# A change to a kernel

A Trainium2 kernel in Tile for eight cores. Each change is traced through the code before it is run; then its result is given, and at the end why.

## The inputs

From the reference program:

~~~python
kernel_name = 'mk_adj_ffn_d2_adj_256_c34b57'
~~~

The reference program's inputs, by name, type and shape, before any split over the cores:

~~~text
x: bfloat16 [3327, 256]
adj: bfloat16 [3327, 3327]
L0_gnn_W: bfloat16 [256, 256]
L0_ffn_Wg: bfloat16 [8, 256]
L0_ffn_bg: bfloat16 [8]
L0_ffn_W1: bfloat16 [8, 1024, 256]
L0_ffn_b1: bfloat16 [8, 1024]
L0_ffn_W2: bfloat16 [8, 256, 1024]
L0_ffn_b2: bfloat16 [8, 256]
L1_gnn_W: bfloat16 [256, 256]
L1_gnn_b: bfloat16 [256]
L1_ffn_ln_w: bfloat16 [256]
L1_ffn_ln_b: bfloat16 [256]
L1_ffn_W: bfloat16 [256, 256]
L1_ffn_b: bfloat16 [256]
~~~

## The kernel

This version passes the check below.

~~~python
import concourse.bass as bass
import concourse.tile as tile
from concourse import mybir
from concourse.masks import make_identity
ACT = mybir.ActivationFunctionType
ALU = mybir.AluOpType
AX = mybir.AxisListType
BF = mybir.dt.bfloat16
HF = mybir.dt.float16
F32 = mybir.dt.float32
I32 = mybir.dt.int32
N = 3327
NP = 3328
PAD = 3224
L = 416
T = 832
Q = 104
KT = 26
EPS = 1e-5
RG = [list(range(8))]
MAGIC = 1594964096.0
K1 = -2.253598286535116
K0 = 2.2827170399537615
def input_shard_spec():
    c = ("core_a", "core_b", "hbm")
    return {"L0_ffn_W1": (c, None, None), "L0_ffn_W2": (c, None, None)}
def kernel(tc, ins, outs):
    nc = tc.nc
    V, S_, G_, PE = nc.vector, nc.scalar, nc.gpsimd, nc.tensor
    out = outs[0]
    pid = nc.partition_id()
    off = pid * Q
    off3 = nc.s_assert_within(off + 3 * T - (pid + 1) // 8, 0, N - Q, skip_runtime_bounds_check_because="pid < 8")
    def mm(o, l, r, start, stop):
        PE.matmul(o, l, r, start=start, stop=stop, skip_group_check=True)
    def allgather(dst, src, pattern, **sizes):
        with tc.collective(replica_groups=RG, shared_outs=[dst], sems=1) as cc:
            inc = cc.remote_dma_broadcast_einops(
                dst, src, remote_sem=cc.sems[0], repeat=pattern, sizes=sizes or None)
            cc.wait_inc(cc.sems[0], inc, acquire=[dst])
    def rsqrt(pool, o, x, shape, name):
        y = pool.tile(shape, F32, name=name + "y")
        z = pool.tile(shape, F32, name=name + "z")
        V.tensor_scalar(y[:].bitcast(I32), x.bitcast(I32), -0.5, MAGIC, ALU.mult, ALU.add)
        V.tensor_tensor(z[:], y[:], y[:], ALU.mult)
        V.tensor_tensor(z[:], z[:], x, ALU.mult)
        V.scalar_tensor_tensor(z[:], z[:], K1, z[:], ALU.add, ALU.mult)
        V.scalar_tensor_tensor(o, z[:], K0, y[:], ALU.add, ALU.mult)
    with tc.sbuf_pool(name="const", bufs=1) as C:
        ib = C.tile([128, 128], BF, name="ib")
        make_identity(nc, ib[:])
        ih = C.tile([128, 128], HF, name="ih")
        V.tensor_copy(ih[:], ib[:])
        i01 = C.tile([128, 128], HF, name="i01")
        V.tensor_scalar(i01[:], ib[:], 0.01, None, ALU.mult)
        if32 = C.tile([128, 128], F32, name="if32")
        V.tensor_copy(if32[:], ib[:])
        oneb = C.tile([1, 128], BF, name="oneb")
        V.memset(oneb[:], 1.0)
        xl = C.tile([Q, 4, 256], BF, name="xl")
        x = ins["x"]
        AP_ = tc.sbuf_pool(name="apool", bufs=1)
        A_pool = AP_.__enter__()
        A = A_pool.tile([Q, 4, NP], BF, name="A")
        adj = ins["adj"]
        for t in range(4):
            o = off + t * T if t < 3 else off3
            nc.sync.dma_start(out=A[:, t, 0:PAD], in_=adj[bass.ds(o, Q), 0:PAD])
            nc.sync.dma_start(out=A[:, t, PAD + 1:NP], in_=adj[bass.ds(o, Q), PAD:N])
            V.memset(A[:, t, PAD:PAD + 1], 0.0)
            S_.dma_start(out=xl[:, t, :], in_=x[bass.ds(o, Q), :])
        WP_ = tc.sbuf_pool(name="wraw", bufs=1)
        WP = WP_.__enter__()
        w1s = WP.tile([128, 8, 256], BF, name="w1s")
        w2s = WP.tile([128, 2, 1024], BF, name="w2s")
        S_.dma_start(out=w1s[:], in_=ins["L0_ffn_W1"][0].rearrange("(b p) d -> p b d", p=128))
        S_.dma_start(out=w2s[:], in_=ins["L0_ffn_W2"][0].rearrange("(b p) d -> p b d", p=128))
        wsm = {}
        for nm in ("L0_gnn_W", "L1_gnn_W", "L1_ffn_W"):
            wsm[nm] = WP.tile([128, 2, 256], BF, name=nm + "s")
            G_.dma_start(out=wsm[nm][:], in_=ins[nm].rearrange("(b p) d -> p b d", p=128))
        wg = WP.tile([8, 256], BF, name="wg")
        G_.dma_start(out=wg[:], in_=ins["L0_ffn_Wg"][:, :])
        bg = C.tile([1, 8], BF, name="bg")
        G_.dma_start(out=bg[:], in_=ins["L0_ffn_bg"][None, :])
        b1s = WP.tile([64, 128], BF, name="b1s")
        G_.dma_start(out=b1s[:], in_=ins["L0_ffn_b1"].rearrange("e (b p) -> (e b) p", p=128))
        b2 = C.tile([8, 256], BF, name="b2")
        G_.dma_start(out=b2[:], in_=ins["L0_ffn_b2"][:, :])
        vec = WP.tile([128, 2, 2], BF, name="vec")
        G_.dma_start(out=vec[:, 0, :], in_=ins["L1_gnn_b"].rearrange("(h p) -> p h", p=128))
        G_.dma_start(out=vec[:, 1, :], in_=ins["L1_ffn_ln_b"].rearrange("(h p) -> p h", p=128))
        fb = C.tile([1, 256], BF, name="fb")
        G_.dma_start(out=fb[:], in_=ins["L1_ffn_b"][None, :])
        lnw = WP.tile([128, 256], BF, name="lnw")
        G_.dma_start(out=lnw[:], in_=ins["L1_ffn_ln_w"][None, :].broadcast_to([128, 256]))
        mrow = WP.tile([1, NP], F32, name="mrow")
        G_.memset(mrow[:], 1.0)
        G_.memset(mrow[:, PAD:PAD + 1], 0.0)
        mdram = nc.dram_tensor("mask_dram", [NP], F32)
        G_.dma_start(out=mdram[None, :], in_=mrow[:])
        mask = C.tile([Q, 4], F32, name="mask")
        nc.sync.dma_start(out=mask[:], in_=mdram[:].rearrange("(t c) -> t c", t=4)[:, bass.ds(off, Q)].rearrange("t q -> q t"))
        WA = C.tile([128, 8, 4096], BF, name="WA")
        wown = WP.tile([128, 4096], BF, name="wown")
        w0T = C.tile([128, 2, 256], BF, name="w0T")
        w1gT = C.tile([128, 2, 256], BF, name="w1gT")
        wfT = WP.tile([128, 2, 256], BF, name="wfT")
        wpT = C.tile([128, 2, 256], HF, name="wpT")
        wgT = C.tile([128, 2, 8], BF, name="wgT")
        b1 = C.tile([128, 64], F32, name="b1")
        cB = C.tile([128, 256], F32, name="cB")
        bcol = C.tile([128, 2], F32, name="bcol")
        V.tensor_copy(bcol[:], vec[:, 0, :])
        AT = C.tile([128, KT, L], BF, name="AT")
        G = C.tile([128, KT, 258], HF, name="G")
        with tc.psum_pool(name="psT", bufs=3) as PT, tc.psum_pool(name="psM", bufs=1) as PM:
            for i in range(4):
                pt = PT.tile([128, 8, 128], BF, name="pt", tag="pt")
                for j in range(8):
                    b = (i % 2) * 8 + j
                    if i < 2:
                        PE.transpose(pt[:, j, :], w1s[:, j, i * 128:(i + 1) * 128], ib[:])
                    else:
                        PE.transpose(pt[:, j, :], w2s[:, b % 2, (b // 2) * 128:(b // 2 + 1) * 128], ib[:])
                (V.tensor_copy if i % 2 else S_.copy)(
                    wown[:, i * 1024:(i + 1) * 1024], pt[:].rearrange("p a b -> p (a b)"))
            allgather(WA[:], wown[:], "R p f -> S p R f")
            deg = C.tile([Q, 4], F32, name="deg")
            junk = WP.tile([Q, NP], BF, name="junk")
            for t in range(4):
                av = A[:, t, :].rearrange("q (p k) -> q k p", k=KT)
                for g, (k0, k1) in enumerate(((0, 9), (9, 18), (18, 26))):
                    pt = PT.tile([128, 9, Q], BF, name="pa", tag="pt")
                    for k in range(k0, k1):
                        PE.transpose(pt[:, k - k0, :], av[:, k], ib[:Q, :Q])
                    eng = V.tensor_copy if (g + t) % 2 else S_.copy
                    eng(AT[:, k0:k1, t * Q:(t + 1) * Q], pt[:, :k1 - k0, :])
                if t % 2:
                    V.tensor_reduce(deg[:, t:t + 1], A[:, t, :], AX.X, ALU.add)
                else:
                    S_.activation(junk[:], A[:, t, :], ACT.Copy, accum_out=deg[:, t:t + 1])
            def tr4(dst, src, idt, dt):
                pt = PT.tile([128, 2, 2, 128], dt, name="pw", tag="pt")
                for kh in range(2):
                    for ob in range(2):
                        PE.transpose(pt[:, kh, ob, :], src[:, ob, kh * 128:(kh + 1) * 128], idt)
                V.tensor_copy(dst[:].rearrange("p k f -> p (k f)"), pt[:].rearrange("p a b c -> p (a b c)"))
            tr4(w0T, wsm["L0_gnn_W"], ib[:], BF)
            tr4(w1gT, wsm["L1_gnn_W"], ib[:], BF)
            tr4(wfT, wsm["L1_ffn_W"], ib[:], BF)
            wps = WP.tile([128, 2, 256], F32, name="wps")
            wph = WP.tile([128, 2, 256], HF, name="wph")
            rm = WP.tile([128, 2], F32, name="rm")
            for h in range(2):
                V.tensor_tensor(wps[:, h, :], wsm["L1_ffn_W"][:, h, :], lnw[:], ALU.mult)
            V.tensor_reduce(rm[:], wps[:], AX.X, ALU.add)
            V.tensor_scalar(rm[:], rm[:], 1.0 / 256, None, ALU.mult)
            for h in range(2):
                V.tensor_scalar(wph[:, h, :], wps[:, h, :], rm[:, h:h + 1], None, ALU.subtract)
            tr4(wpT, wph, ih[:], HF)
            pt = PT.tile([128, 2, 32], BF, name="pg", tag="pt")
            for kh in range(2):
                PE.transpose(pt[:, kh, 0:8], wg[:, kh * 128:(kh + 1) * 128], ib[:8, :8])
            V.tensor_copy(wgT[:], pt[:, :, 0:8])
            pt = PT.tile([128, 64], BF, name="pb", tag="pt")
            PE.transpose(pt[:], b1s[:], ib[:64, :64])
            V.tensor_copy(b1[:], pt[:])
            pc = PM.tile([128, 256], F32, name="pc", tag="pc")
            for kh in range(2):
                mm(pc[:], vec[:, 1, kh:kh + 1].broadcast_to([128, 128]), wfT[:, kh, :], kh == 0, False)
            mm(pc[:], oneb[:, :], fb[:, :], False, True)
            V.tensor_copy(cB[:], pc[:])
            dinv = C.tile([Q, 4], F32, name="dinv")
            V.tensor_scalar(deg[:], deg[:], 1.0, None, ALU.add)
            rsqrt(C, dinv[:], deg[:], [Q, 4], "dg")
            mv = C.tile([Q, 4, 2], F32, name="mv")
            st = C.tile([Q, 4, 6], F32, name="st")
            rs = C.tile([Q, 4], F32, name="rs")
            ve = C.tile([Q, 4], F32, name="ve")
            def ln_stats(src):
                for t in range(4):
                    V.bn_stats(st[:, t, :], src[:, t, :])
                    V.bn_aggr(mv[:, t, :], st[:, t, :])
                V.tensor_scalar(ve[:], mv[:, :, 1], EPS, None, ALU.add)
                rsqrt(C, rs[:], ve[:], [Q, 4], "ln")
            Sl = C.tile([Q, 4, 258], HF, name="Sl")
            ln_stats(xl)
            rd = C.tile([Q, 4], F32, name="rd")
            V.tensor_tensor(rd[:], rs[:], dinv[:], ALU.mult)
            for t in range(4):
                V.tensor_scalar(Sl[:, t, 0:256], xl[:, t, :], mv[:, t, 0:1], rd[:, t:t + 1], ALU.subtract, ALU.mult)
            V.tensor_copy(Sl[:, :, 256], dinv[:])
            V.tensor_copy(Sl[:, :, 257], dinv[:])
            def share(width):
                with tc.collective(replica_groups=RG, shared_outs=[G[:]], sems=1) as cc:
                    inc = 0
                    for t in range(4):
                        inc += cc.remote_dma_broadcast_einops(
                            G[32 * t:32 * t + 32, :, 0:width], Sl[:, t, 0:width], remote_sem=cc.sems[0],
                            repeat="R (a b) f -> S (R a) b f", sizes=dict(a=4))
                    cc.wait_inc(cc.sems[0], inc, acquire=[G[:]])
            share(258)
        WP_.__exit__(None, None, None)
        AP_.__exit__(None, None, None)
        x1 = C.tile([Q, 4, 256], F32, name="x1")
        yt = C.tile([128, 2, 440], HF, name="yt")
        V.memset(yt[:, :, 416:440], 0.0)
        def aggregate(PS):
            ys = [PS.tile([128, L], F32, name=f"y{h}", tag=f"y{h}") for h in range(2)]
            for h in range(2):
                hs = slice(h * 128, h * 128 + 128)
                for k in range(KT):
                    mm(ys[h][:], G[:, k, hs], AT[:, k, :], k == 0, False)
                for t in range(4):
                    mm(ys[h][:, t * Q:(t + 1) * Q], Sl[:, t, hs], ih[:Q, :Q], False, t == 3)
            V.tensor_copy(yt[:, 0, 0:L], ys[0][:])
            S_.copy(yt[:, 1, 0:L], ys[1][:])
        srow = C.tile([1, 440], HF, name="srow")
        V.memset(srow[:], 0.0)
        lT = C.tile([128, 2, 440], HF, name="lT")
        V.memset(lT[:, :, 416:440], 0.0)
        comb = C.tile([Q, 4, 8], F32, name="comb")
        lh = C.tile([Q, 4, 256], HF, name="lh")
        with tc.psum_pool(name="psA", bufs=1) as PS, tc.psum_pool(name="psB", bufs=2) as PB, \
                tc.sbuf_pool(name="tmpA", bufs=2) as TP:
            aggregate(PS)
            for t in range(4):
                p = PB.tile([128, 256], F32, name="p", tag="p")
                for kh in range(2):
                    mm(p[:], yt[:, kh, t * Q:t * Q + 128], w0T[:, kh, :], kh == 0, kh == 1)
                r = TP.tile([Q, 256], F32, name="r")
                S_.activation(r[:], p[:Q, :], ACT.Relu, scale=dinv[:, t:t + 1])
                V.tensor_tensor(x1[:, t, :], r[:], xl[:, t, :], ALU.add)
            ps = PS.tile([1, L], F32, name="ps")
            for k in range(KT):
                mm(ps[:], G[:, k, 256:257], AT[:, k, :], k == 0, False)
            for t in range(4):
                mm(ps[:, t * Q:(t + 1) * Q], Sl[:, t, 256:257], ih[:Q, :Q], False, t == 3)
            V.tensor_copy(srow[:, 0:L], ps[:])
            def transpose_rows(src, dst):
                for t in range(4):
                    pt = PB.tile([128, 2, Q], HF, name="ptr", tag="p")
                    for kh in range(2):
                        PE.transpose(pt[:, kh, :], src[:, t, kh * 128:(kh + 1) * 128], ih[:Q, :Q])
                    V.tensor_copy(dst[:, :, t * Q:(t + 1) * Q], pt[:])
            ln_stats(x1)
            for t in range(4):
                V.tensor_scalar(lh[:, t, :], x1[:, t, :], mv[:, t, 0:1], rs[:, t:t + 1], ALU.subtract, ALU.mult)
            transpose_rows(lh, lT)
            gs = C.tile([Q, 4, 8], F32, name="gs")
            for t in range(4):
                p = PB.tile([128, 256], F32, name="pg2", tag="p")
                for kh in range(2):
                    mm(p[:, 0:8], lT[:, kh, t * Q:t * Q + 128], wgT[:, kh, :], kh == 0, False)
                mm(p[:, 0:8], oneb[:, :], bg[:, :], False, True)
                V.tensor_copy(gs[:, t, :], p[:Q, 0:8])
            m8 = C.tile([Q, 4, 8], F32, name="m8")
            for t in range(4):
                V.max(m8[:, t, :], gs[:, t, :])
            df = C.tile([Q, 4], F32, name="df")
            V.tensor_tensor(df[:], m8[:, :, 1], m8[:, :, 0], ALU.subtract)
            th = C.tile([Q, 4], F32, name="th")
            S_.activation(th[:], df[:], ACT.Tanh, scale=0.5)
            g1 = C.tile([Q, 4], F32, name="g1")
            g2 = C.tile([Q, 4], F32, name="g2")
            V.tensor_scalar(g2[:], th[:], 0.5, 0.5, ALU.mult, ALU.add)
            V.tensor_scalar(g1[:], th[:], -0.5, 0.5, ALU.mult, ALU.add)
            c2 = C.tile([Q, 4, 8], F32, name="c2")
            for t in range(4):
                V.tensor_scalar(comb[:, t, :], gs[:, t, :], m8[:, t, 0:1], g1[:, t:t + 1], ALU.is_equal, ALU.mult)
                V.tensor_scalar(c2[:, t, :], gs[:, t, :], m8[:, t, 1:2], g2[:, t:t + 1], ALU.is_equal, ALU.mult)
            V.tensor_tensor(comb[:], comb[:], c2[:], ALU.add)
            ch = C.tile([Q, 4, 8], HF, name="ch")
            V.tensor_copy(ch[:], comb[:])
            chT = C.tile([8, 440], HF, name="chT")
            V.memset(chT[:], 0.0)
            pt = PB.tile([128, 4, Q], HF, name="pct", tag="p")
            for t in range(4):
                PE.transpose(pt[:8, t, :], ch[:, t, :], ih[:Q, :Q])
            V.tensor_copy(chT[:, 0:L], pt[:8].rearrange("p t q -> p (t q)"))
            for t in range(4):
                p = PB.tile([128, 256], F32, name="pb2", tag="p")
                mm(p[:], chT[:, t * Q:t * Q + 128], b2[:, :], True, True)
                V.tensor_tensor(x1[:, t, :], p[:Q, :], x1[:, t, :], ALU.add)
        hbuf = [C.tile([128, 440], HF, name=f"hb{i}") for i in range(4)]
        for hbt in hbuf:
            V.memset(hbt[:, 416:440], 0.0)
        with tc.psum_pool(name="psH", bufs=3) as PH, tc.psum_pool(name="psY", bufs=2) as PY:
            for e in range(8):
                y = [PY.tile([128, 2, 256], F32, name=f"ye{i}", tag=f"ye{i}") for i in range(2)]
                for hb in range(8):
                    ph = PH.tile([128, L], F32, name="ph", tag="ph")
                    for kh in range(2):
                        c0 = kh * 1024 + hb * 128
                        mm(ph[:], WA[:, e, c0:c0 + 128], lT[:, kh, 0:L], kh == 0, kh == 1)
                    hcur = hbuf[hb % 4]
                    bc = b1[:, e * 8 + hb:e * 8 + hb + 1]
                    if hb % 2:
                        V.tensor_scalar(hcur[:, 0:L], ph[:], bc, 0.0, ALU.add, ALU.max)
                    else:
                        S_.activation(hcur[:, 0:L], ph[:], ACT.Relu, bias=bc)
                    w2 = WA[:, e, 2048 + hb * 256:2048 + (hb + 1) * 256]
                    for t in range(4):
                        mm(y[t // 2][:, t % 2, :], hcur[:, t * Q:t * Q + 128], w2,
                           hb == 0 and t % 2 == 0, hb == 7)
                for t in range(4):
                    V.scalar_tensor_tensor(x1[:, t, :], y[t // 2][:Q, t % 2, :], comb[:, t, e:e + 1],
                                           x1[:, t, :], ALU.mult, ALU.add)
        istdB = C.tile([128, 256], F32, name="istdB")
        qrow = C.tile([1, 256], HF, name="qrow")
        wS = C.tile([128, 2, 256], HF, name="wS")
        with tc.psum_pool(name="psA2", bufs=1) as PS, tc.psum_pool(name="psB2", bufs=2) as PB:
            ln_stats(x1)
            V.tensor_tensor(rs[:], rs[:], mask[:], ALU.mult)
            dg = C.tile([Q, 4], F32, name="dg1")
            V.tensor_scalar(dg[:], deg[:], 0.0, None, ALU.is_gt)
            V.tensor_tensor(dinv[:], dinv[:], dg[:], ALU.mult)
            V.tensor_tensor(rd[:], rs[:], dinv[:], ALU.mult)
            for t in range(4):
                V.tensor_scalar(Sl[:, t, 0:256], x1[:, t, :], mv[:, t, 0:1], rd[:, t:t + 1], ALU.subtract, ALU.mult)
            share(256)
            for t in range(4):
                V.tensor_scalar(lh[:, t, :], x1[:, t, :], mv[:, t, 0:1], rs[:, t:t + 1], ALU.subtract, ALU.mult)
            for t in range(4):
                pt = PB.tile([128, 2, Q], HF, name="ptr2", tag="p")
                for kh in range(2):
                    PE.transpose(pt[:, kh, :], lh[:, t, kh * 128:(kh + 1) * 128], ih[:Q, :Q])
                V.tensor_copy(lT[:, :, t * Q:(t + 1) * Q], pt[:])
            zst = C.tile([128, 2, 6], F32, name="zst")
            zmv = C.tile([128, 2, 2], F32, name="zmv")
            for h in range(2):
                zt = PS.tile([128, L], F32, name=f"zt{h}", tag=f"zt{h}")
                for kh in range(2):
                    mm(zt[:], w1gT[:, kh, h * 128:(h + 1) * 128], lT[:, kh, 0:L], kh == 0, kh == 1)
                V.bn_stats(zst[:, h, :], zt[:])
                V.bn_aggr(zmv[:, h, :], zst[:, h, :])
            zall = C.tile([128, 8, 4], F32, name="zall")
            allgather(zall[:], zmv[:].rearrange("p a b -> p (a b)"), "R p f -> S p R f")
            zv = zall[:].rearrange("p r (h s) -> p h s r", s=2)
            e2 = C.tile([128, 2, 8], F32, name="e2")
            sm = C.tile([128, 2], F32, name="sm")
            sq = C.tile([128, 2], F32, name="sq")
            vr = C.tile([128, 2], F32, name="vr")
            V.tensor_tensor(e2[:], zv[:, :, 0, :], zv[:, :, 0, :], ALU.mult)
            V.tensor_tensor(e2[:], e2[:], zv[:, :, 1, :], ALU.add)
            V.tensor_reduce(sm[:], zv[:, :, 0, :], AX.X, ALU.add)
            V.tensor_reduce(sq[:], e2[:], AX.X, ALU.add)
            V.tensor_scalar(sm[:], sm[:], float(L) / N, None, ALU.mult)
            V.tensor_tensor(vr[:], sm[:], sm[:], ALU.mult)
            V.tensor_scalar(vr[:], vr[:], -float(N) / (N - 1), None, ALU.mult)
            V.scalar_tensor_tensor(vr[:], sq[:], float(L) / (N - 1), vr[:], ALU.mult, ALU.add)
            V.tensor_scalar(vr[:], vr[:], 0.0, None, ALU.max)
            istd = C.tile([128, 2], F32, name="istd")
            rsqrt(C, istd[:], vr[:], [128, 2], "zs")
            V.tensor_tensor(istd[:], istd[:], vr[:], ALU.mult)
            V.tensor_scalar(istd[:], istd[:], 1e-6, None, ALU.add)
            V.reciprocal(istd[:], istd[:])
            V.tensor_tensor(sm[:], sm[:], bcol[:], ALU.add)
            V.tensor_tensor(sm[:], bcol[:], sm[:], ALU.subtract)
            V.tensor_tensor(sm[:], sm[:], istd[:], ALU.mult)
            pi = PS.tile([128, 256], F32, name="pi")
            pq = PS.tile([128, 256], F32, name="pq")
            for h in range(2):
                mm(pi[:, h * 128:(h + 1) * 128], istd[:, h:h + 1].broadcast_to([128, 128]), if32[:], True, True)
                mm(pq[:, h * 128:(h + 1) * 128], sm[:, h:h + 1].broadcast_to([128, 128]), if32[:], True, True)
            V.tensor_copy(istdB[:], pi[:])
            V.tensor_copy(qrow[:], pq[0:1, :])
            for kh in range(2):
                V.tensor_tensor(wS[:, kh, :], w1gT[:, kh, :], istdB[:], ALU.mult)
            aggregate(PS)
            for t in range(4):
                p = PB.tile([128, 256], F32, name="p3", tag="p")
                for kh in range(2):
                    mm(p[:], yt[:, kh, t * Q:t * Q + 128], wS[:, kh, :], kh == 0, False)
                mm(p[:], srow[:, t * Q:t * Q + 128], qrow[:], False, True)
                V.scalar_tensor_tensor(x1[:, t, :], p[:Q, :], dinv[:, t:t + 1], x1[:, t, :], ALU.mult, ALU.add)
        with tc.psum_pool(name="psF", bufs=1) as PF, tc.sbuf_pool(name="ffn", bufs=1) as FP:
            ln_stats(x1)
            vt = [FP.tile([Q, 256], HF, name=f"v{c}") for c in range(4)]
            tt = [FP.tile([Q, 256], HF, name=f"t{c}") for c in range(4)]
            mt = [FP.tile([128, 2, 130], HF, name=f"m{c}") for c in range(4)]
            b1k = [PF.tile([128, 512], F32, name=f"bk{c}") for c in range(4)]
            uk = [PF.tile([128, 512], F32, name=f"uk{c}") for c in range(4)]
            jk = [FP.tile([Q, 128], F32, name=f"jk{c}") for c in range(4)]
            xc = FP.tile([Q, 4, 256], F32, name="xc")
            ob = FP.tile([Q, 4, 256], BF, name="ob")
            og = [FP.tile([Q, 8, 256], BF, name=f"og{c}") for c in range(4)]
            idn = FP.tile([Q, Q], F32, name="idn")
            V.tensor_scalar(idn[:], if32[:Q, :Q], 1.0 / 256, None, ALU.mult)
            sc = [[FP.tile([Q, 1], F32, name=f"s{c}_{i}") for i in range(6)] for c in range(4)]
            for c in range(4):
                V.memset(mt[c][:], 0.0)
                V.memset(mt[c][:, :, 128:130], 1.0 / 256)
                V.tensor_scalar(vt[c][:], x1[:, c, :], mv[:, c, 0:1], rs[:, c:c + 1], ALU.subtract, ALU.mult)
                V.tensor_tensor(xc[:, c, :], x1[:, c, :], cB[:Q, :], ALU.add)
            for it in range(30):
                for c in range(4):
                    v, t_, m, bk, u = vt[c], tt[c], mt[c], b1k[c], uk[c]
                    na, nx, y, z, q, r = sc[c]
                    S_.activation(t_[:], v[:], ACT.Tanh)
                    for h in range(2):
                        mm(bk[:, h * Q:(h + 1) * Q], v[:, h * 128:(h + 1) * 128], ih[:Q, :Q], h == 0, False)
                    for h in range(2):
                        mm(bk[:, h * Q:(h + 1) * Q], t_[:, h * 128:(h + 1) * 128], i01[:Q, :Q], False, h == 1)
                    S_.activation(m[:, :, 0:Q], bk[:, 0:2 * Q].rearrange("p (h q) -> p h q", h=2), ACT.Silu)
                    for h in range(2):
                        mm(bk[:, 208:337], m[:, h, 0:128], m[:, h, 0:129], h == 0, h == 1)
                    for h in range(2):
                        mm(u[:, 0:256], m[:, h, 0:128], wpT[:, h, :], h == 0, h == 1)
                    V.tensor_scalar(na[:], bk[:Q, 336:337], bk[:Q, 336:337], -EPS, ALU.mult, ALU.add)
                    V.tensor_scalar(na[:], na[:], -1.0, None, ALU.mult)
                    V.tensor_tensor_reduce(jk[c][:, :Q], bk[:Q, 208:208 + Q], idn[:], 1.0, na[:], ALU.mult, ALU.add, nx[:])
                    V.tensor_scalar(y[:].bitcast(I32), nx[:].bitcast(I32), -0.5, MAGIC, ALU.mult, ALU.add)
                    V.scalar_tensor_tensor(z[:], y[:], nx[:], y[:], ALU.mult, ALU.mult)
                    V.scalar_tensor_tensor(q[:], z[:], K1, z[:], ALU.add, ALU.mult)
                    V.scalar_tensor_tensor(r[:], q[:], K0, y[:], ALU.add, ALU.mult)
                    if it < 29:
                        V.scalar_tensor_tensor(v[:], u[:Q, 0:256], r[:], cB[:Q, :], ALU.mult, ALU.add)
                    else:
                        V.scalar_tensor_tensor(ob[:, c, :], u[:Q, 0:256], r[:], xc[:, c, :], ALU.mult, ALU.add)
            for c in range(4):
                allgather(og[c][:], ob[:, c, :], "R q f -> S q R f")
                if c < 3:
                    nc.sync.dma_start(
                        out=out[c * T:(c + 1) * T, :].rearrange("(R q) d -> q R d", q=Q), in_=og[c][:])
                else:
                    nc.sync.dma_start(
                        out=out[c * T:PAD, :].rearrange("(R q) d -> q R d", q=Q), in_=og[c][:, 0:7, :])
                    nc.sync.dma_start(out=out[PAD:N, :], in_=og[c][1:Q, 7, :])
~~~

## The check

Each version is built for the chip and then run in the instruction-level simulator with its race detector on. The run must end, and the outputs must be finite and agree with the reference within bounds. A version can fail by a data race, a semaphore race, a deadlock, NaN or inf, wrong values, a read of memory that it has not written, or a refusal by the build. The simulator fills memory that was never written with NaN and refuses most reads of bytes that still belong to an earlier tile. Tile gives a tile its slot at its first write; tiles of one tag take their slots in the order in which the code first writes them, while other ready work may be reordered; a deadlock over slots is found when the kernel is built.

## Change 1, to the kernel above

~~~diff
--- before.py
+++ after.py
@@ -106,7 +106,7 @@
         w0T = C.tile([128, 2, 256], BF, name="w0T")
         w1gT = C.tile([128, 2, 256], BF, name="w1gT")
         wfT = WP.tile([128, 2, 256], BF, name="wfT")
-        wpT = C.tile([128, 2, 256], HF, name="wpT")
+        wpT = C.tile([128, 2, 258], HF, name="wpT")
         wgT = C.tile([128, 2, 8], BF, name="wgT")
         b1 = C.tile([128, 64], F32, name="b1")
         cB = C.tile([128, 256], F32, name="cB")
@@ -145,10 +145,10 @@
                 for kh in range(2):
                     for ob in range(2):
                         PE.transpose(pt[:, kh, ob, :], src[:, ob, kh * 128:(kh + 1) * 128], idt)
-                V.tensor_copy(dst[:].rearrange("p k f -> p (k f)"), pt[:].rearrange("p a b c -> p (a b c)"))
-            tr4(w0T, wsm["L0_gnn_W"], ib[:], BF)
-            tr4(w1gT, wsm["L1_gnn_W"], ib[:], BF)
-            tr4(wfT, wsm["L1_ffn_W"], ib[:], BF)
+                V.tensor_copy(dst, pt[:].rearrange("p a b c -> p a (b c)"))
+            tr4(w0T[:], wsm["L0_gnn_W"], ib[:], BF)
+            tr4(w1gT[:], wsm["L1_gnn_W"], ib[:], BF)
+            tr4(wfT[:], wsm["L1_ffn_W"], ib[:], BF)
             wps = WP.tile([128, 2, 256], F32, name="wps")
             wph = WP.tile([128, 2, 256], HF, name="wph")
             rm = WP.tile([128, 2], F32, name="rm")
@@ -158,7 +158,8 @@
             V.tensor_scalar(rm[:], rm[:], 1.0 / 256, None, ALU.mult)
             for h in range(2):
                 V.tensor_scalar(wph[:, h, :], wps[:, h, :], rm[:, h:h + 1], None, ALU.subtract)
-            tr4(wpT, wph, ih[:], HF)
+            V.memset(wpT[:, :, 256:258], 1.0 / 256)
+            tr4(wpT[:, :, 0:256], wph, ih[:], HF)
             pt = PT.tile([128, 2, 32], BF, name="pg", tag="pt")
             for kh in range(2):
                 PE.transpose(pt[:, kh, 0:8], wg[:, kh * 128:(kh + 1) * 128], ib[:8, :8])
@@ -377,48 +378,114 @@
                 V.scalar_tensor_tensor(x1[:, t, :], p[:Q, :], dinv[:, t:t + 1], x1[:, t, :], ALU.mult, ALU.add)
         with tc.psum_pool(name="psF", bufs=1) as PF, tc.sbuf_pool(name="ffn", bufs=1) as FP:
             ln_stats(x1)
-            vt = [FP.tile([Q, 256], HF, name=f"v{c}") for c in range(4)]
-            tt = [FP.tile([Q, 256], HF, name=f"t{c}") for c in range(4)]
-            mt = [FP.tile([128, 2, 130], HF, name=f"m{c}") for c in range(4)]
-            b1k = [PF.tile([128, 512], F32, name=f"bk{c}") for c in range(4)]
-            uk = [PF.tile([128, 512], F32, name=f"uk{c}") for c in range(4)]
-            jk = [FP.tile([Q, 128], F32, name=f"jk{c}") for c in range(4)]
+            us = [FP.tile([128, 256], HF, name=f"us{c}") for c in range(4)]
+            v0 = [FP.tile([Q, 256], HF, name=f"v0{c}") for c in range(4)]
+            dg = [FP.tile([128, Q], HF, name=f"dg{c}") for c in range(4)]
+            tt = [FP.tile([128, 2, Q], HF, name=f"t{c}") for c in range(4)]
+            mt = [FP.tile([128, 2, 128], HF, name=f"m{c}") for c in range(4)]
+            ms = [FP.tile([128, 2, 128], HF, name=f"ms{c}") for c in range(4)]
+            vk = [PF.tile([128, 512], F32, name=f"vk{c}") for c in range(4)]
+            uk = PF.tile([128, 4, 512], F32, name="uk")
             xc = FP.tile([Q, 4, 256], F32, name="xc")
             ob = FP.tile([Q, 4, 256], BF, name="ob")
             og = [FP.tile([Q, 8, 256], BF, name=f"og{c}") for c in range(4)]
-            idn = FP.tile([Q, Q], F32, name="idn")
-            V.tensor_scalar(idn[:], if32[:Q, :Q], 1.0 / 256, None, ALU.mult)
-            sc = [[FP.tile([Q, 1], F32, name=f"s{c}_{i}") for i in range(6)] for c in range(4)]
+            m1 = FP.tile([128, 1], HF, name="m1")
+            V.memset(m1[:], 1.0 / 256)
+            sc = [[FP.tile([Q, 2], F32, name=f"s{g}_{i}") for i in range(6)] for g in range(2)]
             for c in range(4):
                 V.memset(mt[c][:], 0.0)
-                V.memset(mt[c][:, :, 128:130], 1.0 / 256)
-                V.tensor_scalar(vt[c][:], x1[:, c, :], mv[:, c, 0:1], rs[:, c:c + 1], ALU.subtract, ALU.mult)
+                V.memset(ms[c][:], 0.0)
+                V.memset(dg[c][96:128, :], 1.0)
+                V.tensor_copy(us[c][96:128, :], cB[96:128, :])
+                V.tensor_scalar(v0[c][:], x1[:, c, :], mv[:, c, 0:1], rs[:, c:c + 1], ALU.subtract, ALU.mult)
                 V.tensor_tensor(xc[:, c, :], x1[:, c, :], cB[:Q, :], ALU.add)
+            ops = []
+            def op(eng, dur, deps, fn):
+                ops.append((eng, dur, deps, fn))
+                return len(ops) - 1
+            def vt_mm(it, c):
+                for h in range(2):
+                    hs = slice(h * 128, h * 128 + 128)
+                    o = vk[c][:, h * Q:(h + 1) * Q]
+                    if it == 0:
+                        mm(o, v0[c][:, hs], ih[:Q, :Q], h == 0, False)
+                    else:
+                        mm(o, us[c][0:105, hs], dg[c][0:105, :], h == 0, False)
+            def u_mm(c):
+                for h in range(2):
+                    mm(uk[:, c, 0:257], mt[c][:, h, :], wpT[:, h, 0:257], h == 0, h == 1)
+            def e_mm(c):
+                for h in range(2):
+                    mm(uk[:, c, 257:258], ms[c][:, h, :], m1[:], h == 0, h == 1)
+            last = {}
             for it in range(30):
-                for c in range(4):
-                    v, t_, m, bk, u = vt[c], tt[c], mt[c], b1k[c], uk[c]
-                    na, nx, y, z, q, r = sc[c]
-                    S_.activation(t_[:], v[:], ACT.Tanh)
-                    for h in range(2):
-                        mm(bk[:, h * Q:(h + 1) * Q], v[:, h * 128:(h + 1) * 128], ih[:Q, :Q], h == 0, False)
-                    for h in range(2):
-                        mm(bk[:, h * Q:(h + 1) * Q], t_[:, h * 128:(h + 1) * 128], i01[:Q, :Q], False, h == 1)
-                    S_.activation(m[:, :, 0:Q], bk[:, 0:2 * Q].rearrange("p (h q) -> p h q", h=2), ACT.Silu)
-                    for h in range(2):
-                        mm(bk[:, 208:337], m[:, h, 0:128], m[:, h, 0:129], h == 0, h == 1)
-                    for h in range(2):
-                        mm(u[:, 0:256], m[:, h, 0:128], wpT[:, h, :], h == 0, h == 1)
-                    V.tensor_scalar(na[:], bk[:Q, 336:337], bk[:Q, 336:337], -EPS, ALU.mult, ALU.add)
-                    V.tensor_scalar(na[:], na[:], -1.0, None, ALU.mult)
-                    V.tensor_tensor_reduce(jk[c][:, :Q], bk[:Q, 208:208 + Q], idn[:], 1.0, na[:], ALU.mult, ALU.add, nx[:])
-                    V.tensor_scalar(y[:].bitcast(I32), nx[:].bitcast(I32), -0.5, MAGIC, ALU.mult, ALU.add)
-                    V.scalar_tensor_tensor(z[:], y[:], nx[:], y[:], ALU.mult, ALU.mult)
-                    V.scalar_tensor_tensor(q[:], z[:], K1, z[:], ALU.add, ALU.mult)
-                    V.scalar_tensor_tensor(r[:], q[:], K0, y[:], ALU.add, ALU.mult)
+                for g in range(2):
+                    a, x_, y, z, q, r = sc[g]
+                    cs = (2 * g, 2 * g + 1)
+                    E2, MU = uk[:Q, 2 * g:2 * g + 2, 257], uk[:Q, 2 * g:2 * g + 2, 256]
+                    d = {}
+                    for c in cs:
+                        k = last.get(c, [])
+                        v = op("P", .12, k, lambda it=it, c=c: vt_mm(it, c))
+                        t = op("A", .225, [v], lambda c=c: S_.activation(
+                            tt[c][:].rearrange("p h q -> p (h q)"), vk[c][:, 0:2 * Q], ACT.Tanh))
+                        i = op("P", .12, [t], lambda c=c: mm(
+                            vk[c][:, 0:2 * Q], i01[:], tt[c][:].rearrange("p h q -> p (h q)"), False, True))
+                        d[c, "s"] = op("A", .225, [i], lambda c=c: S_.activation(
+                            mt[c][:, :, 0:Q], vk[c][:, 0:2 * Q].rearrange("p (h q) -> p h q", h=2), ACT.Silu))
+                        d[c, "m"] = op("V", .17, [d[c, "s"]], lambda c=c: V.tensor_tensor(
+                            ms[c][:, :, 0:Q], mt[c][:, :, 0:Q], mt[c][:, :, 0:Q], ALU.mult))
+                        d[c, "u"] = op("P", .27, [d[c, "s"]], lambda c=c: u_mm(c))
+                        d[c, "e"] = op("P", .08, [d[c, "m"]], lambda c=c: e_mm(c))
+                    qa = op("A", .06, [d[c, "u"] for c in cs], lambda a=a, MU=MU: S_.square(a[:], MU))
                     if it < 29:
-                        V.scalar_tensor_tensor(v[:], u[:Q, 0:256], r[:], cB[:Q, :], ALU.mult, ALU.add)
-                    else:
-                        V.scalar_tensor_tensor(ob[:, c, :], u[:Q, 0:256], r[:], xc[:, c, :], ALU.mult, ALU.add)
+                        e0 = op("A", .27, [d[cs[0], "u"]], lambda c=cs[0]: S_.copy(us[c][0:Q, :], uk[:Q, c, 0:256]))
+                        e1 = op("V", .33, [d[cs[1], "u"]], lambda c=cs[1]: V.tensor_copy(us[c][0:Q, :], uk[:Q, c, 0:256]))
+                        ev = (e0, e1)
+                    o = op("V", .07, [qa] + [d[c, "e"] for c in cs], lambda a=a, x_=x_, E2=E2: V.scalar_tensor_tensor(
+                        x_[:], E2, EPS, a[:], ALU.add, ALU.subtract))
+                    o = op("V", .07, [o], lambda x_=x_, y=y: V.tensor_scalar(
+                        y[:].bitcast(I32), x_[:].bitcast(I32), -0.5, MAGIC, ALU.mult, ALU.add))
+                    o = op("V", .07, [o], lambda y=y, z=z: V.tensor_tensor(z[:], y[:], y[:], ALU.mult))
+                    o = op("V", .07, [o], lambda x_=x_, z=z: V.tensor_tensor(z[:], z[:], x_[:], ALU.mult))
+                    o = op("V", .07, [o], lambda q=q, z=z: V.scalar_tensor_tensor(q[:], z[:], K1, z[:], ALU.add, ALU.mult))
+                    o = op("V", .07, [o], lambda q=q, y=y, r=r: V.scalar_tensor_tensor(r[:], q[:], K0, y[:], ALU.add, ALU.mult))
+                    for j, c in enumerate(cs):
+                        if it < 29:
+                            n = op("V", .15, [o], lambda c=c, j=j, r=r: V.tensor_scalar(
+                                dg[c][0:Q, :], ih[:Q, :Q], r[:, j:j + 1], None, ALU.mult))
+                            last[c] = [n, ev[j]]
+                        else:
+                            op("V", .36, [o], lambda c=c, j=j, r=r: V.scalar_tensor_tensor(
+                                ob[:, c, :], uk[:Q, c, 0:256], r[:, j:j + 1], xc[:, c, :], ALU.mult, ALU.add))
+            n = len(ops)
+            succ = [[] for _ in range(n)]
+            for i, (_, _, deps, _) in enumerate(ops):
+                for p in deps:
+                    succ[p].append(i)
+            lat = lambda p, i: 0.06 if ops[p][0] == ops[i][0] == "V" else (0.0 if ops[p][0] == ops[i][0] else 0.12)
+            rem = [0.0] * n
+            for i in range(n - 1, -1, -1):
+                rem[i] = ops[i][1] + max([lat(i, s) + rem[s] for s in succ[i]], default=0.0)
+            ndep = [len(o[2]) for o in ops]
+            ready = [0.0] * n
+            pend = [i for i in range(n) if not ndep[i]]
+            free = {"P": 0.0, "A": 0.0, "V": 0.0}
+            order = []
+            while pend:
+                i = min(pend, key=lambda i: (max(ready[i], free[ops[i][0]]), -rem[i]))
+                pend.remove(i)
+                t0 = max(ready[i], free[ops[i][0]])
+                free[ops[i][0]] = t0 + ops[i][1]
+                order.append(i)
+                for s in succ[i]:
+                    ready[s] = max(ready[s], t0 + ops[i][1] + lat(i, s))
+                    ndep[s] -= 1
+                    if not ndep[s]:
+                        pend.append(s)
+            with tc.manual_schedule():
+                for i in order:
+                    ops[i][3]()
             for c in range(4):
                 allgather(og[c][:], ob[:, c, :], "R q f -> S q R f")
                 if c < 3:
~~~

### Trace

1. The diff, hunk by hunk.
 - `wpT` grows from `[128, 2, 256]` to `[128, 2, 258]` HF.
 - `tr4` takes an AP as `dst` and copies `pt` as `p a (b c)`. Three callers pass `w0T[:]`, `w1gT[:]` and `wfT[:]`.
 - Before the fourth `tr4` call, `wpT[:, :, 256:258]` is memset to 1/256. The call then writes `wpT[:, :, 0:256]`.
 - In the last stage, `vt`, `jk`, `idn` and the four `bk`/`uk` pairs go. `us`, `v0`, `dg`, transposed `tt`, `ms`, four `vk` banks, a four-bank `uk`, `m1` and paired `sc` tiles come.
 - The 30-iteration loop becomes a list `ops`, list-scheduled in Python and emitted under `tc.manual_schedule()`.

2. `tr4`. `pt` is `[128, 2, 2, 128]`, so `p a (b c)` gives `[128, 2, 256]`. `dst` is `[128, 2, 256]` in all four calls, with row step 258 for `wpT`. Element (kh, ob·128+c) lands where it did before. Columns 256 and 257 come from the memset, so `wpT[:, h, 0:257]` is fully written. This hunk is sound.

3. Space. PSUM: `vk` takes 4 × 2048 B and `uk` takes 4·512·4 = 8192 B, 16384 B in all, which is all 8 banks. The old code also used 8. SBUF in `ffn`: the removed tiles come to 2048+2048+2080+2048+416 = 8640 B, and the added ones to 2048+2048+832+1664+2048+2048 = 10688 B. That is about 2 KiB more, at a point where `wraw` and `apool` are already closed. `wpT` grows by 8 B. No pressure appears.

4. Iteration 0 values, c=0. `vt_mm` puts `v0[:, 0:128]` against `ih[:Q, :Q]` into `vk[0][:, 0:104]` with start, then the second half into 104:208 without start. The first clears the bank's bits, so the second overwrites. The result is v transposed, features on 128 partitions. Tanh goes to `tt`, 208 columns. `i01[:]` as stationary adds 0.01·tanh over 0:208 with start False; the bits there are set by the two matmuls, so it adds. Silu gives `mt[:, :, 0:104]`. This matches the old v + 0.01·tanh(v), transposed.

5. Iteration 1 and a middle trip. The operands are `us[c][0:105, hs]` and `dg[c][0:105, :]`. Who wrote row 104? `us[c][96:128, :]` was copied from `cB`, and the evacuations write only 0:104, so row 104 keeps cB. `dg[c][96:128, :]` was set to 1.0 and the diagonal write covers 0:104, so row 104 stays 1.0. The product is u[q]·r[q] + cB, the old `v`. Partition start 96 with 32 rows is a quadrant start. `cB` has all 128 rows, from `pc`. No unwritten row is read.

6. Statistics. Can `e_mm` damage `u_mm`, since both use start in one bank? `u_mm(c)` issues its two matmuls in one call, and `e_mm(c)` likewise, so neither group is open when the other begins, provided emission order is kept on PE. The Trainium skill (PSUM) says first_mm clears bits, not data, so columns 0:257 survive a later start at 257, and column 257 survives the reverse order. The existing `pi` has two starts in one bank before a read of both, the same pattern. Column 256 is mean(m), 257 is mean(m²). `x_` = E2 + EPS − mean², which is the old `nx`. `ms` is an fp16 square, about 5e-4 relative per term, averaged over 256 terms in fp32. With silu outputs the mean² is well below E2, so cancellation is mild.

7. The rsqrt: z = y·y, z·x, (z+K1)·z, (q+K0)·y, the same polynomial as the helper `rsqrt`. Rounding of `us` and `dg` to fp16 replaces the old rounding of `v` to fp16, so the error is of the same order. The last trip uses fp32 `uk`, `r` and `xc`.

8. Operand rules. `S_.square(a, MU)` reads `uk[:Q, 2g:2g+2, 256]`, two banks, into SBUF; the Trainium skill (Advanced Engine Details) allows one instruction to read several PSUM banks. `scalar_tensor_tensor` for `x_` has one PSUM tensor, E2, and one SBUF tensor, `a`. All matmul operands are fp16. N is 257 at most. The method `S_.square` is not used elsewhere in the printed code, so its existence rests on the builder.

9. Does the Python order keep every reuse? The order is topological in the listed deps; hidden overwrites need a path.
 - `uk[c]` rewritten by `u`(it+1): path `u` ← `s` ← `i` ← `t` ← `v` ← `[n, ev[j]]`. `n` follows the `o` chain, which reads MU and E2 for both c; `ev[j]` is the evacuation. Covered.
 - `mt[c]` rewritten by Silu(it+1): its readers are `u`, reached through `ev[j]`, and `m`, reached through `n` ← `o` ← `e` ← `m`. Covered.
 - `ms[c]`: reader `e`, through `n`. Covered.
 - `us[c]` and `dg[c]` rewritten in it: reader `v`(it), upstream of `u` and so of the evacuation and `n`. Covered.
 - `a`, `x_`, `y`, `z`, `q`, `r`, shared per g: `qa`(it+1) needs `u` of both c, hence both `n`(it), the last readers of `r`. Covered.
 - `vk[c]`, `tt[c]`: chained through `s` and `i`. Covered.
 On trip 29 nothing is evacuated and `ob` reads `uk` directly.

10. Late binding. Every lambda binds `it`, `c`, `j`, `a`, `x_`, `y`, `z`, `q`, `r`, `MU` and `E2` by default argument wherever these change. `us`, `dg`, `vk`, `mt` and `uk` are not rebound before emission; `n`, `i`, `p` and `o` are, but no lambda uses them. The old `dg` tile is finished with.

11. Bank conflicts. Within bank c, ACT may copy `uk[:Q, c, 0:256]` while PE writes column 257, or DVE may evacuate c1 while ACT squares MU across banks 2g and 2g+1. The bytes are disjoint but the bank is shared, and the listed deps do not order these pairs. What closes it? Tile's dependency tracking serializes any same-bank pair of two engines within one tensor, and `uk` is one tile. Following one emission order, such waits form no cycle. The body of `manual_schedule` is not shown; its name and use suggest it only fixes the order.

12. Weighing. Values, reuse and initialisation all close. The riskiest new access is the two-bank `S_.square(a[:], MU)` beside `e_mm` and the evacuations, closed by same-bank serialization on the single tile `uk = PF.tile([128, 4, 512], F32, name="uk")`. What remains is unseen builder behaviour (`S_.square`, `manual_schedule`) and a small accuracy risk. The forecast is a pass.

Verdict before the run: it passes the check (chance of passing: 80 in 100).

### Result

The version deadlocked.

~~~text
concourse.bass_interp.DeadlockException: Deadlock detected!
Tile m1_1524 (needed by I-1562, InstMemset from kernel.py::396) is waiting for a slot of tag 'm1' (without tag= or offset=, a tile's tag is its name) of pool 'ffn' (bufs=1); all of that tag's slots are held by m1_1542.
If the tiles on a line above must be live at the same time, raise bufs= for their tag or give some of them another tag.
Core 0, ins I-1599, InstActivation from kernel.py::434 deadlocked waiting for instruction I-1562, InstMemset from kernel.py::396 to complete in instruction I-1599
Core 0, ins I-1603, InstActivation from kernel.py::434 deadlocked waiting for instruction I-1599, InstActivation from kernel.py::434 to start in instruction I-1603
Core 0, ins I-1604, InstTensorTensor from kernel.py::436 deadlocked waiting for instruction I-1599, InstActivation from kernel.py::434 to complete in instruction I-1604
Core 0, ins I-1604, InstTensorTensor from kernel.py::436 deadlocked waiting for instruction I-1562, InstMemset from kernel.py::396 to complete in instruction I-1604
Core 0, ins I-1605, InstMatmult from kernel.py::35 deadlocked waiting for instruction I-1599, InstActivation from kernel.py::434 to complete in instruction I-1605
Core 0, ins I-1605, InstMatmult from kernel.py::35 deadlocked waiting for instruction I-1562, InstMemset from kernel.py::396 to complete in instruction I-1605
Core 0, ins I-1606, InstMatmult from kernel.py::35 deadlocked waiting for instruction I-1599, InstActivation from kernel.py::434 to complete in instruction I-1606
Core 0, ins I-1606, InstMatmult from kernel.py::35 deadlocked waiting for instruction I-1562, InstMemset from kernel.py::396 to complete in instruction I-1606
Core 0, ins I-1606, InstMatmult from kernel.py::35 deadlocked waiting for instruction I-1605, InstMatmult from kernel.py::35 to start in instruction I-1606
Core 0, ins I-1607, InstActivation from kernel.py::434 deadlocked waiting for instruction
~~~

## Trying a fix

The message says that tile m1_1524, needed by memset I-1562, waits for tag 'm1' of pool 'ffn' (bufs=1), held by m1_1542. The list `mt` names its tiles f"m{c}", so `mt[1]` is "m1"; change 1 adds `m1 = FP.tile([128, 1], HF, name="m1")`. Counting from `mt[1]`, the new tile is the 18th created after it, which fits 1524 and 1542. `V.memset(m1[:], 1.0 / 256)` comes first and takes the slot. The memset of `mt[1]` then waits for its release, but its last readers, the `e_mm` matmuls, come after the Silu into `mt[1]`, likely I-1599, which waits for I-1562. The message is cut after I-1607. Both tiles are live together, so a repair that keeps both must supply separate slots. Renaming the constant does that alone; bufs=2 on the pool would double every tag. No other name in `ffn` or `psF` repeats.

~~~diff
--- before.py
+++ after.py
@@ -390,5 +390,5 @@
             ob = FP.tile([Q, 4, 256], BF, name="ob")
             og = [FP.tile([Q, 8, 256], BF, name=f"og{c}") for c in range(4)]
-            m1 = FP.tile([128, 1], HF, name="m1")
+            m1 = FP.tile([128, 1], HF, name="mone")
             V.memset(m1[:], 1.0 / 256)
             sc = [[FP.tile([Q, 2], F32, name=f"s{g}_{i}") for i in range(6)] for g in range(2)]
~~~

With its own tag the constant keeps its slot to the last `e_mm`, while `mt[1]` takes the only slot of "m1" at its memset, so the circle is gone. The cost is 2 B per partition before padding, beside a 10688 B set of added tiles. The build had already traced the whole loop. What it could hide is numeric: fp16 squares in `ms`, fp16 `us`, and shared banks of `uk`. These look sound, so a pass is likely. Chance of passing: 85 in 100.

The patched version passed the check.

The pass confirms that the shared tag was the deadlock and that no second fault hid behind it in this check; the patched version was not run on a chip. The patch cures the fault, adds no order and gives up no part of the change, only one small slot in `ffn`. The name `dg1` also occurs twice, but in the separate pools `const` and `ffn`, so nothing else needs mending.

## Why change 1 failed

The deciding rule is in the message: without `tag=` or `offset=`, "a tile's tag is its name", so equal names in one pool share its `bufs` slots, even when one name comes from an f-string. By the check's rules the slot goes to the tile first written, not to the one first created. Before the change `name=f"m{c}"` had no namesake in `ffn`: the 1/256 values were columns 128:130 of each `mt` tile and the diagonal of a tile named `idn`.

On a chip. The build stops while the instructions are being ordered, so no program exists and nothing reaches a chip.

The trace in hindsight. No step visited tile tags. Step 1 listed `m1` among the new tiles but left out the re-created `mt`, and did not expand `name=f"m{c}"` for c=1. Step 3 added bytes as if every tile had its own slot, and left out the 2 B of `m1`. Step 9 tested overwrites of data, not slots. Step 12 then declared that reuse closes and weighed bank order, accuracy and the unseen `S_.square` and `manual_schedule`.

Writing out `m0`, `m1`, `m2`, `m3` beside `name="m1"` in `bufs=1`, then noting that the constant's memset comes first and that `e_mm(1)`, which reads the constant, needs squares computed from `mt[1]`, would have shown the cycle before the run.

Step 6's claim that mean² is "well below E2" rested on no printed line; the patched version's outputs stayed within bounds, which shows only that the error was small enough in this check. Step 8's doubt about `S_.square` and step 11's reliance on same-bank serialization hid no fault that the check found, since the patched version keeps those lines.

To carry over. When a change adds a named tile to a pool, expand every f-string name in that pool and look for equal tags. If the tiles of one tag outnumber `bufs`, follow which is written first and whether its release needs a later one.
